# A change to a kernel

A Trainium2 kernel in raw Bass. Each change is traced through the code before it is run; then its result is given, and at the end why.

## The inputs

The reference program's inputs, by name, type and shape:

~~~text
x: float32 [8, 128, 512]
ctx_4096: float32 [8, 128, 512]
mask_1x1xSxS2_bk0: bool [1, 1, 128, 128]
mask_Bx1x4096_ff1: float32 [8, 1, 512]
L0_xattn_Wq: float32 [512, 4096]
L0_xattn_Wk: float32 [512, 1024]
L0_xattn_Wv: float32 [512, 1024]
L0_xattn_Wo: float32 [4096, 512]
L0_ffn_gate_t: int32 [1792, 512]
L0_ffn_up_t: int32 [1792, 512]
L0_ffn_down_t: int32 [512, 1792]
L0_ffn_gate_s: float32 [1792]
L0_ffn_up_s: float32 [1792]
L0_ffn_down_s: float32 [512]
L1_xattn_Wq: float32 [64, 128]
L1_xattn_bq: float32 [64]
L1_xattn_Wk: float32 [64, 128]
L1_xattn_bk: float32 [64]
L1_xattn_Wv: float32 [64, 128]
L1_xattn_bv: float32 [64]
L1_xattn_Wo: float32 [128, 64]
L1_xattn_bo: float32 [128]
L1_ffn_W: float32 [512, 512]
L1_ffn_bias: float32 [512]
L1_ffn_A: float32 [16, 16, 512]
L1_ffn_Bf: float32 [16, 512, 16]
L1_ffn_coeffs: float32 [16]
L1_ffn_scales: float32 [16]
~~~

## The kernel

This version passes the check below. Parts that the changes do not touch are left out, as marked.

~~~python
from contextlib import ExitStack
import concourse.bass as bass
from concourse import mybir
F32 = mybir.dt.float32
F32R = mybir.dt.float32r
F16 = mybir.dt.float16
I32 = mybir.dt.int32
U8 = mybir.dt.uint8
ALU = mybir.AluOpType
ACT = mybir.ActivationFunctionType
AX = mybir.AxisListType
P = 128
B, S, D = 8, 128, 512
KT = D // P
NH, NKV = 32, 8
G = NH // NKV
DH = 128
HB = 4
HR = HB * S
# ... lines 20 to 23 left out
def raw(ap):
    return ap.bitcast(F32)
# ... lines 26 to 52 left out
def prepare(nc, io, mem):
    with ExitStack() as ctx:
        sb = lambda name, shape, dt: ctx.enter_context(nc.sbuf_tensor(name, shape, dt))
        sem = stage_semaphores(nc, ctx, "prep_")
        mask_keys = sb("mask_keys", [P, S], U8)
        allowed = sb("allowed", [P, S], F32)
        ones = sb("ones", [P, P], F32)
        keep = sb("keep", [P, S], F32)
        empty = sb("empty", [P, S], F32)
        count_ps = ctx.enter_context(nc.psum_tensor("count_ps", [P, S], F32))
# ... lines 63 to 74 left out
        def _(pool):
# ... lines 76 to 78 left out
            nc.gpsimd.memset(raw(mem["pick"][:]), 0.0).then_inc(consts, 1)
            pool.wait_ge(consts, 4)
            nc.gpsimd.affine_select(out=mem["ident"][:], in_=mem["ident"][:], compare_op=ALU.not_equal,
                                    fill=1.0, base=0, pattern=[[-1, P]], channel_multiplier=1).then_inc(consts, 1)
            for b in range(HB):
                nc.gpsimd.memset(raw(mem["pick"][:, b, b:b + 1]), 1.0).then_inc(consts, 1)
# ... lines 85 to 92 left out
        def _(dve):
# ... lines 94 to 96 left out
            nc.vector.tensor_scalar(keep[:], count_ps[:], 0.0, None, ALU.is_gt).then_inc(step, 1)
            nc.vector.tensor_scalar(empty[:], count_ps[:], 0.0, None, ALU.is_equal).then_inc(step, 1)
            dve.wait_ge(step, 3)
            nc.vector.tensor_tensor(allowed[:], allowed[:], empty[:], ALU.add).then_inc(step, 1)
            dve.wait_ge(step, 4)
            nc.vector.tensor_scalar(mem["mask_bias"][:], allowed[:], 1.0, BIG, ALU.subtract, ALU.mult).then_inc(step, 1)
            dve.wait_ge(tab_in, 32)
            nc.vector.tensor_tensor(mem["cos_q"][:], mem["cos_k"][:], keep[:], ALU.mult).then_inc(step, 1)
            nc.vector.tensor_tensor(mem["sin_q"][:], mem["sin_k"][:], keep[:], ALU.mult).then_inc(step, 1)
# ... lines 106 to 113 stand in the diff
        sem = stage_semaphores(nc, ctx, "l0_")
        ring = sb("ring", [P, RING, 512], F32)
        raw_k = sb("raw_k", [P, KT, DH], F32)
        ctxT = [sb(f"ctxT_{n}", [P, KT, HR], F32R) for n in ("hi", "lo")]
        xnT = [sb(f"xnT_{n}", [P, KT, HR], F32R) for n in ("hi", "lo")]
        v_all = sb("v_all", [P, HB, NKV * DH], F32)
        wa = [sb(f"wa_{n}", [P, KT, 512], F32R) for n in ("hi", "lo")]
        wo = [sb(f"wo_{n}", [P, G, D], F32R) for n in ("hi", "lo")]
        wk = [sb(f"wk_{n}", [P, KT, DH], F32R) for n in ("hi", "lo")]
        kT = [sb(f"kT_{n}", [P, HR], F32R) for n in ("hi", "lo")]
        qT = [sb(f"qT_{n}", [P, G, HR], F32R) for n in ("hi", "lo")]
        vg = [sb(f"vg_{n}", [P, HB, DH], F32R) for n in ("hi", "lo")]
        oT = [sb(f"oT_{n}", [P, HB, G * S], F32R) for n in ("hi", "lo")]
        o_raw = sb("o_raw", [P, HB, G * S], F32)
        rinv = sb("rinv", [P, HB, G * S], F32)
        sum_rows = sb("sum_rows", [HB, G * S], F32)
        SPREAD = HB * G * S // P
        spread = sb("spread", [P, SPREAD], F32)
        spread_inv = sb("spread_inv", [P, SPREAD], F32)
        prob = sb("prob", [P, 2, G * S], F32)
        pT = [sb(f"pT_{n}", [P, 2, G * S], F32R) for n in ("hi", "lo")]
        rope_a = sb("rope_a", [P, 2, HR], F32)
        rope_b = sb("rope_b", [P, 2, HR], F32)
        rinv_dram = nc.dram_tensor("rinv_dram", (HB, G * S), F32).ap()
        xn = o_raw
        proj_ps = [ps("proj0_ps"), ps("proj1_ps")]
        s_ps = [ps("s0_ps"), ps("s1_ps")]
        o_ps = ps("o_ps")
        sum_ps = ps("sum_ps")
# ... lines 143 to 167 stand in the diff
            with eng.Fori(1, NKV - 1) as g:
                body(g, False, False)
            body(NKV - 1, False, True)
        wq_d = io["Wq0"].rearrange("(k p) n -> p k n", p=P)
        wk_d = io["Wk0"].rearrange("(k p) n -> p k n", p=P)
        wv_d = io["Wv0"].rearrange("(k p) n -> p k n", p=P)
        wo_d = io["Wo0"].rearrange("(k p) n -> p k n", p=P)
# ... lines 175 to 193 stand in the diff
                sp.wait_ge(inv_done, head(g, 1, 1))
                sp.dma_start(rinv_dram.rearrange("b n -> (b n)").rearrange("(p c) -> p c", p=P), spread_inv[:]).then_inc(inv_out, 16)
                sp.wait_ge(inv_out, head(g, 16, 16))
                sp.dma_start(rinv[:].rearrange("p b n -> p (b n)"),
                             rinv_dram.rearrange("b n -> (b n)").rearrange("(o n) -> o n", o=1)
                             .to_broadcast([P, HB * G * S])).then_inc(rinv_in, 16)
            def body(g, first, last):
                if not first:
                    rinv_of(g - 1)
                if not last:
                    sp.wait_ge(wk_hi, head(g, 1, 1))
# ... lines 205 to 264 stand in the diff
            def wk_split(g):
                if not (isinstance(g, int) and g == 0):
                    act.wait_ge(k_mm, head(g, 1, 0))
                act.wait_ge(raw_k_in, head(g, 16, 16))
                nc.scalar.activation(wk[0][:], raw_k[:], ACT.Copy).then_inc(wk_hi, 1)
            wk_split(0)
# ... lines 271 to 277 stand in the diff
                act.wait_ge(k_full, head(g, 1, 1))
                if not (isinstance(g, int) and g == 0):
                    act.wait_ge(s_mm, head(g, HB, 0))
                nc.scalar.activation(kT[0][:], rope_a[:, 1, :], ACT.Copy).then_inc(k_hi, 1)
            keys_hi(0)
            def norm_hi(g, b):
                act.wait_ge(o_norm, head(g, HB, b + 1))
                nc.scalar.activation(oT[0][:, b, :], o_raw[:, b, :], ACT.Copy).then_inc(o_hi, 1)
            def body(g, first, last):
# ... lines 287 to 306 stand in the diff
                        act.wait_ge(p_lo, head(g, HB, b - 1))
                    nc.scalar.activation(prob[:, b % 2, :], s_ps[b % 2][:], ACT.Tanh, scale=TANH_SCALE).then_inc(s_tanh, 1)
                def exp(b):
                    act.wait_ge(s_masked, head(g, HB, b + 1))
                    nc.scalar.activation(prob[:, b % 2, :], prob[:, b % 2, :], ACT.Exp, scale=CAP).then_inc(p_exp, 1)
                    act.wait_ge(p_exp, head(g, HB, b + 1))
                    if not (first and b < 2):
                        act.wait_ge(o_mm, head(g, HB, b - 1))
                    nc.scalar.activation(pT[0][:, b % 2, :], prob[:, b % 2, :], ACT.Copy).then_inc(p_hi, 1)
                def out(b):
                    act.wait_ge(o_mm, head(g, HB, b + 1))
# ... lines 318 to 342 stand in the diff
                act.wait_ge(sum_mm, head(g, 1, 1))
                if not first:
# ... lines 345 to 353 stand in the diff
        def _(dve):
            for b in range(HB):
                nc.vector.tensor_scalar(xn[:, b:b + 1, :], mem["x_acc"][:, bass.ds(half * HB + b, 1), :],
                                        mem["mv"][:].rearrange("p b s -> p (b s)")[:, bass.ds((half * HB + b) * 2, 1)],
                                        mem["rstd"][:, bass.ds(half * HB + b, 1)], ALU.subtract, ALU.mult).then_inc(xn_done, 1)
            for b in range(HB):
                dve.wait_ge(xn_hi, once(b + 1, HB))
                nc.vector.tensor_tensor(xnT[1][:, :, b * S:(b + 1) * S], s_ps[b % 2][:].rearrange("p (k s) -> p k s", k=KT),
                                        raw(xnT[0][:, :, b * S:(b + 1) * S]), ALU.subtract).then_inc(xn_lo, 1)
# ... lines 363 to 381 stand in the diff
                    dve.wait_ge(inv_out, head(g, 16, 0))
                nc.vector.reciprocal(spread_inv[:], spread[:]).then_inc(inv_done, 1)
            def rotary(slot, src, cos, sin, done):
                a = rope_a[:, slot, :].rearrange("p (b t) -> p b t", b=HB)
                r = rope_b[:, slot, :].rearrange("p (b t) -> p b t", b=HB)
                s = src[:].rearrange("p (b t) -> p b t", b=HB)
                wide = lambda t, lo, hi: t[lo:hi, :].unsqueeze(1).to_broadcast([hi - lo, HB, S])
# ... lines 389 to 394 stand in the diff
                nc.vector.tensor_tensor(o_raw[:, b, :], o_raw[:, b, :], rinv[:, b, :], ALU.mult).then_inc(o_norm, 1)
            def norm_lo(g, b):
                dve.wait_ge(o_hi, head(g, HB, b + 1))
                nc.vector.tensor_tensor(oT[1][:, b, :], o_raw[:, b, :], raw(oT[0][:, b, :]), ALU.subtract).then_inc(o_lo, 1)
            def add_y(g, b):
                dve.wait_ge(y_mm, head(g, HB, b + 1))
                nc.vector.tensor_tensor(mem["x_acc"][:, bass.ds(half * HB + b, 1), :], mem["x_acc"][:, bass.ds(half * HB + b, 1), :],
                                        y_ps[b % 2][:].unsqueeze(1), ALU.add).then_inc(y_add, 1)
            def keys(g):
                dve.wait_ge(k_mm, head(g, 1, 1))
                if not (isinstance(g, int) and g == 0):
                    dve.wait_ge(q_lo, head(g, G, 0))
                rotary(1, k_ps, mem["cos_k"], mem["sin_k"], k_mul)
            def keys_add(g):
                dve.wait_ge(k_mul, head(g, 1, 1))
                nc.vector.tensor_tensor(rope_a[:, 1, :], rope_a[:, 1, :], rope_b[:, 1, :], ALU.add).then_inc(k_full, 1)
            def keys_lo(g):
                dve.wait_ge(k_hi, head(g, 1, 1))
                nc.vector.tensor_tensor(kT[1][:], rope_a[:, 1, :], raw(kT[0][:]), ALU.subtract).then_inc(k_lo, 1)
            keys(0)
            keys_add(0)
            keys_lo(0)
            def body(g, first, last):
                def queries(h):
                    dve.wait_ge(q_mm, head(g, G, h + 1))
                    if h >= 2:
# ... lines 421 to 427 stand in the diff
                def weights_lo(b):
                    dve.wait_ge(p_hi, head(g, HB, b + 1))
                    nc.vector.tensor_tensor(pT[1][:, b % 2, :], prob[:, b % 2, :], raw(pT[0][:, b % 2, :]), ALU.subtract).then_inc(p_lo, 1)
                if not first:
                    reciprocal(g - 1)
                queries(0)
                if not first:
                    dve.wait_ge(o_mm, head(g, HB, 0))
                else:
                    dve.wait_ge(v_out, once(8, 8))
                nc.vector.tensor_scalar(vg[0][:], v_all[:, :, bass.ds(g * DH, DH)], 1.0, None, ALU.mult).then_inc(vg_hi, 1)
                queries(1)
                queries_lo(0)
                dve.wait_ge(vg_hi, head(g, 1, 1))
                nc.vector.tensor_tensor(vg[1][:], v_all[:, :, bass.ds(g * DH, DH)], raw(vg[0][:]), ALU.subtract).then_inc(vg_lo, 1)
                queries(2)
                queries_lo(1)
# ... lines 445 to 478 stand in the diff
            for b in range(HB):
                norm(g, b)
            for b in range(HB):
                norm_lo(g, b)
            for b in range(HB):
                add_y(g, b)
        @block.tensor
        def _(pe):
            def product(out, w, x, wsl, xsl):
                n = 0
                for k in range(KT):
                    for a, c in split_passes(w[0], w[1], x[0], x[1]):
                        last = nc.tensor.matmul(out, wsl(a, k), xsl(c, k), start=(n == 0), stop=(n == 3 * KT - 1))
                        n += 1
                return last
            for b in range(HB):
                pe.wait_ge(xn_done, once(b + 1, HB))
                if b >= 2:
                    pe.wait_ge(xn_lo, once(b - 1, HB))
                for k in range(KT):
# ... lines 499 to 506 stand in the diff
                    product(proj_ps[b % 2][:], ctxT, (wa, wo)[c], lambda a, k: a[:, k, b * S:(b + 1) * S], lambda a, k: a[:, k, :]).then_inc(v_mm, 1)
# ... lines 508 to 515 stand in the diff
                for h in range(G):
                    for a, c in split_passes(oT[0], oT[1], wo[0], wo[1]):
                        last_mm = nc.tensor.matmul(y_ps[b % 2][:], a[:, b, h * S:(h + 1) * S], c[:, h, :],
                                                   start=(n == 0), stop=(n == 3 * G - 1))
                        n += 1
                last_mm.then_inc(y_mm, 1)
            def keys(g):
                pe.wait_ge(wk_lo, head(g, 1, 1))
                if not (isinstance(g, int) and g <= 1):
                    pe.wait_ge(y_add, head(g - 1, HB, 0))
                product(k_ps[:], wk, ctxT, lambda a, k: a[:, k, :], lambda a, k: a[:, k, :]).then_inc(k_mm, 1)
# ... lines 527 to 537 stand in the diff
                def scores(b):
                    if b == 0:
                        pe.wait_ge(k_lo, head(g, 1, 1))
                        pe.wait_ge(q_lo, head(g, G, G))
                    if b >= 2 or not first:
                        pe.wait_ge(s_tanh, head(g, HB, b - 1))
                    for n, (a, c) in enumerate(split_passes(kT[0], kT[1], qT[0], qT[1])):
                        last = nc.tensor.matmul(s_ps[b % 2][:], a[:, b * S:(b + 1) * S], c[:, :, b * S:(b + 1) * S],
                                                start=(n == 0), stop=(n == 2))
                    last.then_inc(s_mm, 1)
                def outputs(b):
                    pe.wait_ge(p_lo, head(g, HB, b + 1))
# ... lines 550 to 583 left out
            for b in range(HB):
                y_of(NKV - 1, b, False, True)
def normalised_columns(nc, mem, xn, xnT, banks, sem):
    ln_sems = [sem(n) for n in ("stat", "aggr", "eps_added", "rstd_done")]
    xn_done, xn_tr, xn_hi, xn_lo = (sem(n) for n in ("xn_done", "xn_tr", "xn_hi", "xn_lo"))
    ln_vector, ln_pool = row_statistics(nc, mem, ln_sems, lambda dve, b: None)
    columns = lambda part, b: part[:, :, b * S:(b + 1) * S]
    bank = lambda b: banks[b % 2][:].rearrange("p (k s) -> p k s", k=KT)
    def vector(dve):
        ln_vector(dve)
        dve.wait_ge(ln_sems[3], 1)
        def lo(b):
            dve.wait_ge(xn_hi, b + 1)
            nc.vector.tensor_tensor(columns(xnT[1], b), bank(b), raw(columns(xnT[0], b)), ALU.subtract).then_inc(xn_lo, 1)
        for b in range(B):
            nc.vector.tensor_scalar(xn[:, b, :], mem["x_acc"][:, b, :], mem["mv"][:, b, 0:1], mem["rstd"][:, b:b + 1],
                                    ALU.subtract, ALU.mult).then_inc(xn_done, 1)
# ... lines 601 to 604 left out
    def scalar(act):
        for b in range(B):
            act.wait_ge(xn_tr, b + 1)
            nc.scalar.activation(columns(xnT[0], b), bank(b), ACT.Copy).then_inc(xn_hi, 1)
    def tensor(pe):
        for b in range(B):
            pe.wait_ge(xn_done, b + 1)
            if b >= 2:
                pe.wait_ge(xn_lo, b - 1)
            for k in range(KT):
                last = nc.tensor.transpose(banks[b % 2][:, k * S:(k + 1) * S], xn[:, b, k * P:(k + 1) * P], mem["ident"][:])
            last.then_inc(xn_tr, 1)
    return vector, ln_pool, scalar, tensor, xn_lo
# ... lines 618 to 620 left out
def layer0_ffn(nc, io, mem):
    with ExitStack() as ctx:
        sb = lambda name, shape, dt=F32: ctx.enter_context(nc.sbuf_tensor(f"ffn_{name}", shape, dt))
        ps = lambda name: ctx.enter_context(nc.psum_tensor(f"ffn_{name}", [P, 512], F32))
        sem = stage_semaphores(nc, ctx, "ffn_")
        FW = FG * P
        xnT = [sb(f"xnT_{n}", [P, KT, B * S], F32R) for n in ("hi", "lo")]
        w_raw = {"gate": sb("gate_raw", [P, KT, FW], I32), "up": sb("up_raw", [P, KT, FW], I32), "down": sb("down_raw", [P, FG, D], I32)}
        w = {n: [sb(f"{n}_{part}", list(w_raw[n].shape), F32R) for part in ("hi", "lo")] for n in w_raw}
        y_acc = sb("y_acc", [P, B, D])
        hT = [sb(f"hT_{n}", [P, FG, B * S], F32R) for n in ("hi", "lo")]
        silu = sb("silu", [P, 2, HR])
        hidden = sb("hidden", [P, 2, HR])
# ... lines 634 to 638 left out
        vector_ln, pool_ln, scalar_ln, tensor_ln, xn_lo = normalised_columns(nc, mem, xn, xnT, y_ps, sem)
# ... lines 640 to 642 left out
        (scales_in, down_s_in, now_set, gu_mm, silu_done, h_full, h_hi, h_lo, y_mm, y_add, y_scaled, cleared) = [sem(n) for n in (
            "scales_in down_s_in now_set gu_mm silu_done h_full h_hi h_lo y_mm y_add y_scaled cleared").split()]
# ... lines 645 to 654 left out
        def _(sp):
# ... lines 656 to 659 left out
            sp.dma_start(down_s[:], io["down_s"].rearrange("(o n) -> o n", o=1).to_broadcast([P, D])).then_inc(down_s_in, 16)
            with sp.Fori(0, NG - 1) as i:
                for name, src in (("gate", gate_d[:, :, bass.ds(i * FW + FW, FW)]), ("up", up_d[:, :, bass.ds(i * FW + FW, FW)]),
                                  ("down", down_d[:, bass.ds(i * FG + FG, FG), :])):
                    sp.wait_ge(w_lo[name], i + 1)
                    sp.dma_start(w_raw[name][:], src).then_inc(w_in[name], 16)
        @block.gpsimd
        def _(pool):
            pool_ln(pool)
            pool.wait_ge(xn_lo, B)
            nc.gpsimd.memset(y_acc[:], 0.0).then_inc(cleared, 1)
        @block.scalar
        def _(act):
            def split(name, i):
                act.wait_ge(w_in[name], i * 16 + 16)
                nc.scalar.activation(w[name][0][:], w_raw[name][:], ACT.Copy).then_inc(w_hi[name], 1)
# ... lines 676 to 679 left out
            def body(i, first, last):
# ... lines 681 to 687 left out
                def hi(n):
                    r, t = n // 2, n % 2
                    act.wait_ge(h_full, i * 4 + (n + 1))
                    if not first:
                        act.wait_ge(y_mm, i * B + (HB * (r + 1) - B))
                    nc.scalar.activation(hT[0][:, t, r * HR:(r + 1) * HR], hidden[:, n % 2, :], ACT.Copy).then_inc(h_hi, 1)
                gate(0)
                gate(1)
                hi(0)
                gate(2)
                hi(1)
                gate(3)
                hi(2)
                hi(3)
                if not last:
# ... lines 703 to 705 left out
                    act.wait_ge(y_mm, i * B + B)
# ... lines 707 to 709 left out
        def _(dve):
            def split(name, i):
                dve.wait_ge(w_hi[name], i + 1)
                nc.vector.tensor_tensor(w[name][1][:], w_raw[name][:], raw(w[name][0][:]), ALU.subtract).then_inc(w_lo[name], 1)
# ... lines 714 to 718 left out
            def body(i, first, last):
                nc.vector.tensor_scalar(now[:].unsqueeze(1), scales[:, bass.ds(i, 1), :] if not isinstance(i, int) else scales[:, i:i + 1, :],
                                        1.0, None, ALU.mult).then_inc(now_set, 1)
                dve.wait_ge(now_set, i + 1)
                def product(n):
# ... lines 724 to 727 left out
                    nc.vector.scalar_tensor_tensor(hidden[:, n % 2, :], up_ps[n % 2][:], now[:, FG + t:FG + t + 1], silu[:, n % 2, :],
                                                   ALU.mult, ALU.mult).then_inc(h_full, 1)
                def lo(n):
                    r, t = n // 2, n % 2
                    dve.wait_ge(h_hi, i * 4 + (n + 1))
                    nc.vector.tensor_tensor(hT[1][:, t, r * HR:(r + 1) * HR], hidden[:, n % 2, :],
                                            raw(hT[0][:, t, r * HR:(r + 1) * HR]), ALU.subtract).then_inc(h_lo, 1)
# ... lines 735 to 747 left out
                for b in range(B):
                    dve.wait_ge(y_mm, i * B + (b + 1))
# ... lines 750 to 755 left out
            for b in range(B):
                nc.vector.tensor_tensor(y_acc[:, b, :], y_acc[:, b, :], down_s[:], ALU.mult).then_inc(y_scaled, 1)
# ... lines 758 to 761 left out
        def _(pe):
            tensor_ln(pe)
            def body(i, first, last):
                pe.wait_ge(w_lo["gate"], i + 1)
                pe.wait_ge(w_lo["up"], i + 1)
                if first:
                    pe.wait_ge(xn_lo, B)
                for n in range(4):
# ... lines 770 to 772 left out
                    for name, bank in (("gate", gate_ps), ("up", up_ps)):
                        m = 0
                        for k in range(KT):
                            for a, c in split_passes(w[name][0], w[name][1], xnT[0], xnT[1]):
                                last_mm = nc.tensor.matmul(bank[n % 2][:], a[:, k, t * P:(t + 1) * P], c[:, k, r * HR:(r + 1) * HR],
# ... lines 778 to 781 left out
                for b in range(B):
# ... lines 783 to 787 left out
                    for t in range(FG):
                        for a, c in split_passes(hT[0], hT[1], w["down"][0], w["down"][1]):
                            last_mm = nc.tensor.matmul(y_ps[b % 2][:], a[:, t, b * S:(b + 1) * S], c[:, t, :],
                                                       start=(m == 0), stop=(m == 3 * FG - 1))
                            m += 1
                    last_mm.then_inc(y_mm, 1)
# ... lines 794 to 801 left out
def layer1_attention(nc, io, mem):
    with ExitStack() as ctx:
        sb = lambda name, shape, dt=F32: ctx.enter_context(nc.sbuf_tensor(f"att_{name}", shape, dt))
        ps = lambda name, shape, dt=F32: ctx.enter_context(nc.psum_tensor(f"att_{name}", shape, dt))
# ... lines 806 to 808 left out
        ctx_s = [sb(f"ctx_{n}", [P, D], F32R) for n in ("hi", "lo")]
        xn = sb("xn", [P, 1, D])
        xn_s = [sb(f"xn_{n}", [P, D], F32R) for n in ("hi", "lo")]
# ... lines 812 to 814 left out
        qk_s = [sb(f"qk_{n}", [P, 4, P], F32R) for n in ("hi", "lo")]
        wv_raw = sb("wv_raw", [P, E1])
        wv_s = [sb(f"wv_{n}", [P, E1], F32R) for n in ("hi", "lo")]
# ... lines 818 to 821 left out
        q_full = sb("q_full", [P, 2, D])
# ... lines 823 to 831 left out
        prob_s = [sb(f"prob_{n}", [P, 2, H1, P], F16) for n in ("hi", "lo")]
        pT = [sb(f"pT_{n}", [P, 2, H1, P], F16) for n in ("hi", "lo")]
# ... lines 834 to 854 left out
        def _(sp):
# ... lines 856 to 858 left out
            sp.dma_start(bv[:], io["bv1"].rearrange("(o n) -> o n", o=1).to_broadcast([P, E1])).then_inc(w_in, 16)
            sp.dma_start(own[:], io["own"]).then_inc(w_in, 16)
            sp.dma_start(ctx_raw[:], io["ctx"][0]).then_inc(ctx_in, 16)
            sp.dma_start(mem["seen_all"][:].rearrange("p b n -> p (b n)"),
                         io["key_mask"].rearrange("b o n -> (b o n)").rearrange("(o n) -> o n", o=1).to_broadcast([P, B * D])).then_inc(seen_in, 16)
            with sp.Fori(0, B - 1) as b:
                sp.wait_ge(ctx_lo, b + 1)
                sp.dma_start(ctx_raw[:].unsqueeze(1), io["ctx"].rearrange("b d s -> d b s")[:, bass.ds(b + 1, 1), :]).then_inc(ctx_in, 16)
        @block.gpsimd
        def _(pool):
# ... lines 869 to 872 left out
            def body(b, first):
                pool.wait_ge(ctx_hi, b + 1)
                nc.gpsimd.tensor_tensor(ctx_s[1][:], ctx_raw[:], raw(ctx_s[0][:]), ALU.subtract).then_inc(ctx_lo, 1)
                pool.wait_ge(v1, b + 1)
                nc.gpsimd.tensor_tensor(v_rest[:], v_full[:], vT[:, :, :, 0:DH1], ALU.subtract).then_inc(rest, 1)
                pool.wait_ge(v2, b + 1)
                nc.gpsimd.tensor_tensor(v_rest[:], v_rest[:], vT[:, :, :, DH1:2 * DH1], ALU.subtract).then_inc(rest, 1)
                pool.wait_ge(k_lo, b + 1)
                pool.wait_ge(k_mask, b + 1)
                if not first:
                    pool.wait_ge(s_mm, b * NP)
# ... lines 884 to 888 left out
                for p in range(NP):
                    pool.wait_ge(p_hi, b * NP + (p + 1))
                    nc.gpsimd.tensor_tensor(prob_s[1][:, p % 2], prob[:, p % 2], prob_s[0][:, p % 2], ALU.subtract).then_inc(p_lo, 1)
            batches(pool, body)
        @block.scalar
        def _(act):
            act.wait_ge(wide, 2)
            nc.scalar.activation(qk_s[0][:], qk_wide[:].rearrange("p a t e -> p a (t e)"), ACT.Copy).then_inc(wide_hi, 1)
            nc.scalar.activation(wv_s[0][:], wv_raw[:], ACT.Copy).then_inc(wv_hi, 1)
            def body(b, first):
                act.wait_ge(ctx_in, b * 16 + 16)
                if not first:
                    act.wait_ge(v_mm, b)
                nc.scalar.activation(ctx_s[0][:], ctx_raw[:], ACT.Copy).then_inc(ctx_hi, 1)
# ... lines 903 to 905 left out
                nc.scalar.activation(xn_s[0][:], xn[:, 0, :], ACT.Copy).then_inc(xn_hi, 1)
                for g in range(2):
                    act.wait_ge(q_mm, b * 2 + (g + 1))
                    if not first:
                        act.wait_ge(s_mm, b * NP)
                        act.wait_ge(q_lo, b)
                    nc.scalar.activation(q_full[:, g, :], sc_ps[0][:, g, :], ACT.Identity, bias=bias[:, g:g + 1]).then_inc(q_out, 1)
                    nc.scalar.activation(q_s[:, g, :], sc_ps[0][:, g, :], ACT.Identity, bias=bias[:, g:g + 1]).then_inc(q_hi, 1)
# ... lines 914 to 917 left out
                nc.scalar.activation(k_s[:], k_full[:], ACT.Copy).then_inc(k_hi, 1)
# ... lines 919 to 921 left out
                nc.scalar.activation(vT[:, :, :, 0:DH1], v_full[:], ACT.Copy).then_inc(v1, 1)
                act.wait_ge(rest, b * 2 + 1)
                nc.scalar.activation(vT[:, :, :, DH1:2 * DH1], v_rest[:], ACT.Copy).then_inc(v2, 1)
                act.wait_ge(rest, b * 2 + 2)
                nc.scalar.activation(vT[:, :, :, 2 * DH1:3 * DH1], v_rest[:], ACT.Copy).then_inc(v3, 1)
                def exp(p):
                    act.wait_ge(s_sub, b * NP + (p + 1))
                    nc.scalar.activation(prob[:, p % 2], prob[:, p % 2], ACT.Exp, scale=DH1 ** -0.5).then_inc(p_exp, 1)
                    act.wait_ge(p_exp, b * NP + (p + 1))
                    if p >= 2 or not first:
                        act.wait_ge(t_mm, b * NP + (p - 1))
                    nc.scalar.activation(prob_s[0][:, p % 2], prob[:, p % 2], ACT.Copy).then_inc(p_hi, 1)
                def turned(p):
# ... lines 935 to 937 left out
                    nc.scalar.activation(pT[0][:, p % 2], t_ps[0][:], ACT.Copy).then_inc(t_hi, 1)
# ... lines 939 to 945 left out
        def _(dve):
# ... lines 947 to 949 left out
            for n in range(2):
                nc.vector.tensor_copy(qk_wide[:, 2 * n:2 * n + 2, 0:3, :],
                                      qk_raw[:, n, :].rearrange("p (g e) -> p g e", g=2).unsqueeze(2).to_broadcast([P, 2, 3, 32])).then_inc(wide, 1)
            dve.wait_ge(wide_hi, 1)
            nc.vector.tensor_tensor(qk_s[1][:], qk_wide[:].rearrange("p a t e -> p a (t e)"), raw(qk_s[0][:]), ALU.subtract).then_inc(wide_lo, 1)
            dve.wait_ge(wv_hi, 1)
            nc.vector.tensor_tensor(wv_s[1][:], wv_raw[:], raw(wv_s[0][:]), ALU.subtract).then_inc(wv_lo, 1)
            dve.wait_ge(ln_sems[3], 1)
            dve.wait_ge(seen_in, 16)
            def body(b, first):
                at = bass.ds(b, 1)
                if not first:
                    dve.wait_ge(xn_lo, b)
                    dve.wait_ge(k_mask, b)
                nc.vector.tensor_scalar(xn[:], mem["x_acc"][:, at, :], mem["mv"][:].rearrange("p b s -> p (b s)")[:, bass.ds(b * 2, 1)],
                                        mem["rstd"][:, at], ALU.subtract, ALU.mult).then_inc(xn_full, 1)
                nc.vector.tensor_scalar(seen[:].unsqueeze(1), mem["seen_all"][:, at, :], 0.0, None, ALU.is_gt).then_inc(is_seen, 1)
                dve.wait_ge(xn_hi, b + 1)
                nc.vector.tensor_tensor(xn_s[1][:], xn[:, 0, :], raw(xn_s[0][:]), ALU.subtract).then_inc(xn_lo, 1)
                dve.wait_ge(is_seen, b + 1)
                for g in range(2):
                    dve.wait_ge(k_mm, b * 2 + (g + 1))
                    nc.vector.scalar_tensor_tensor(k_full[:, g, :], sc_ps[1][:, g, :], bias[:, 2 + g:3 + g], seen[:], ALU.add, ALU.mult).then_inc(k_out, 1)
                dve.wait_ge(v_mm, b + 1)
                if not first:
                    dve.wait_ge(v3, b)
                nc.vector.tensor_tensor(v_full[:], v_ps.rearrange("p (a h c) -> p a h c", a=NP, h=H1),
                                        bv[:].rearrange("p (h c) -> p h c", h=H1).unsqueeze(1).to_broadcast([P, NP, H1, DH1]), ALU.add).then_inc(v_out, 1)
                dve.wait_ge(q_hi, b * 2 + 2)
                nc.vector.tensor_tensor(q_s[64:96], q_full[64:96], raw(q_s[64:96]), ALU.subtract).then_inc(q_lo, 1)
                dve.wait_ge(k_hi, b + 1)
                nc.vector.tensor_tensor(k_s[32:64], k_full[32:64], raw(k_s[32:64]), ALU.subtract).then_inc(k_lo, 1)
                nc.vector.tensor_scalar(k_s[96:128], seen[96:128].unsqueeze(1).to_broadcast([32, 2, D]), 1.0,
                                        own[96:128, HG:HG + 1], ALU.subtract, ALU.mult).then_inc(k_mask, 1)
# ... lines 984 to 990 left out
                def centre(p):
                    dve.wait_ge(s_mm, b * NP + (p + 1))
# ... lines 993 to 997 left out
                    if p >= 2 or not first:
                        dve.wait_ge(p_lo, b * NP + (p - 1))
                    nc.vector.tensor_tensor(prob[:, p % 2], scores, top[:, p % 2, :].unsqueeze(2).to_broadcast([P, H1, P]),
                                            ALU.subtract).then_inc(s_sub, 1)
# ... lines 1002 to 1087 left out
def layer1_rest(nc, io, mem, out):
    NE = 2
    with ExitStack() as ctx:
        sb = lambda name, shape, dt=F32: ctx.enter_context(nc.sbuf_tensor(f"rest_{name}", shape, dt))
        ps = lambda name: ctx.enter_context(nc.psum_tensor(f"rest_{name}", [P, 512], F32))
        sem = stage_semaphores(nc, ctx, "rest_")
        wo_raw = sb("wo_raw", [E1, P])
        wo_s = [sb(f"wo_{n}", [E1, P], F32R) for n in ("hi", "lo")]
        bo = sb("bo", [P, 1])
        gelu = sb("gelu", [E1, 2, D])
        gelu_s = [sb(f"gelu_{n}", [E1, 2, D], F32R) for n in ("hi", "lo")]
        masked = sb("masked", [P, 2, D])
        a_raw = sb("a_raw", [P, NE, D])
        a_s = [sb(f"a_{n}", [P, NE, D], F32R) for n in ("hi", "lo")]
        b_raw = sb("b_raw", [P, NE, D])
        b_s = [sb(f"b_{n}", [P, NE, D], F32R) for n in ("hi", "lo")]
# ... lines 1104 to 1106 left out
        w1_s = [sb(f"w1_{n}", [P, KT, D], F32R) for n in ("hi", "lo")]
        bias = sb("bias", [P, D])
        xn = sb("xn", [P, B, D])
        xnT = [sb(f"xnT_{n}", [P, KT, B * S], F32R) for n in ("hi", "lo")]
# ... lines 1111 to 1114 left out
        vector_ln, pool_ln, scalar_ln, tensor_ln, xn_lo = normalised_columns(nc, mem, xn, xnT, tr_ps, sem)
# ... lines 1116 to 1254 left out
        mem = {
            "x_acc": sb("x_acc", [P, B, D]),
            "cos_k": sb("cos_k", [P, S]), "sin_k": sb("sin_k", [P, S]),
            "cos_q": sb("cos_q", [P, S]), "sin_q": sb("sin_q", [P, S]),
            "mask_bias": sb("mask_bias", [P, S]), "ident": sb("ident", [P, P]),
            "minus_half": sb("minus_half", [P, B]), "pick": sb("pick", [P, HB, P], F32R),
# ... lines 1261 to 1284 left out
def kernel(**inputs):
# ... lines 1286 to 1317 left out
    io = {n: nc.dram_tensor(f"in_{n}", a.shape, mybir.dt.from_np(a.dtype), kind="ExternalInput").ap()
# ... lines 1319 to 1323 left out
~~~

## The check

Each version is built for the chip and then run in the instruction-level simulator with its race detector on. The run must end, and the outputs must be finite and agree with the reference within bounds. A version can fail by a data race, a semaphore race, a deadlock, NaN or inf, wrong values, a read of memory that it has not written, or a refusal by the build. The simulator fills memory that was never written with NaN and refuses most reads of bytes that still belong to an earlier tile.

## Change 1, to the kernel above

~~~diff
--- before.py
+++ after.py
@@ -106,8 +106,8 @@
             ln_vector(dve)
 def layer0_attention(nc, io, mem):
     RING = 4
-    CTX, WV0, WV1, WQ0, LOOP = 0, 4, 8, 12, 16
-    PIECES = LOOP + 8 * NKV - 4
+    FILLS = 4 * (NKV + 1)
+    USES = 3 + 2 * NKV
     with ExitStack() as ctx:
         sb = lambda name, shape, dt: ctx.enter_context(nc.sbuf_tensor(name, shape, dt))
         ps = lambda name, shape=[P, 512]: ctx.enter_context(nc.psum_tensor(name, shape, F32))
@@ -143,25 +143,22 @@
         y_ps = [ps("y0_ps"), ps("y1_ps")]
         k_ps = y_ps[1]
         ring_in = [sem(f"ring_in{i}") for i in range(RING)]
-        (raw_k_in, piece_hi, piece_lo, xn_done, xn_tr, xn_hi, xn_lo,
+        (raw_k_in, ctx_hi, ctx_lo, wa_hi, wa_lo, wo_hi, wo_lo, xn_done, xn_tr, xn_hi, xn_lo,
          v_mm, v_out, k_mm, k_mul, k_full, k_hi, k_lo, wk_hi, wk_lo, vg_hi, vg_lo,
-         q_mm, q_mul, q_full, q_hi, q_lo, s_mm, s_tanh, s_masked, p_exp, p_hi, p_lo,
+         q_mm, q_mul, q_shift, q_sin, q_full, q_hi, q_lo, s_mm, s_tanh, s_masked, p_exp, p_hi, p_lo,
          o_mm, sum_mm, o_out, sum_out, spread_in, inv_done, inv_out, rinv_in, o_norm, o_hi, o_lo, y_mm, y_add) = [
             sem(n) for n in (
-                "raw_k_in piece_hi piece_lo xn_done xn_tr xn_hi xn_lo "
+                "raw_k_in ctx_hi ctx_lo wa_hi wa_lo wo_hi wo_lo xn_done xn_tr xn_hi xn_lo "
                 "v_mm v_out k_mm k_mul k_full k_hi k_lo wk_hi wk_lo vg_hi vg_lo "
-                "q_mm q_mul q_full q_hi q_lo s_mm s_tanh s_masked p_exp p_hi p_lo "
+                "q_mm q_mul q_shift q_sin q_full q_hi q_lo s_mm s_tanh s_masked p_exp p_hi p_lo "
                 "o_mm sum_mm o_out sum_out spread_in inv_done inv_out rinv_in o_norm o_hi o_lo y_mm y_add").split()]
         half = ctx.enter_context(nc.Fori(0, B // HB))
         def once(n, per):
             return half * per + n
         def head(g, per, n):
             return half * (NKV * per) + g * per + n
-        def wq_pieces(g, j):
-            return once(WQ0 + j + 1, PIECES) if isinstance(g, int) and g == 0 else half * PIECES + g * 8 + (LOOP - 8 + j + 1)
-        def wo_pieces(g, j):
-            last = isinstance(g, int) and g == NKV - 1
-            return half * PIECES + g * 8 + ((LOOP if last else LOOP + 4) + j + 1)
+        def fill(g, n):
+            return half * FILLS + 4 * g + (4 + n)
         block = ctx.enter_context(nc.Block())
         def heads(eng, body):
             body(0, True, False)
@@ -175,19 +172,21 @@
         ctx_d = io["ctx_t"].rearrange("(k p) n -> p k n", p=P)
         @block.sync
         def _(sp):
-            def piece(src, slot, uses_before, free):
-                if free is not None:
-                    sp.wait_ge(piece_hi, free)
-                    sp.wait_ge(piece_lo, free)
+            def piece(src, slot, before=None, done=None):
+                if before is not None:
+                    sp.wait_ge(before[0], done)
+                    sp.wait_ge(before[1], done)
                 sp.dma_start(ring[:, slot:slot + 1, :], src).then_inc(ring_in[slot], 16)
+            in_ctx, in_wa, in_wo = (ctx_hi, ctx_lo), (wa_hi, wa_lo), (wo_hi, wo_lo)
             for j in range(4):
-                piece(ctx_d[:, j:j + 1, bass.ds(half * HR, HR)], j, 0, None)
-            for c in range(2):
-                for j in range(4):
-                    piece(wv_d[:, j:j + 1, c * 512:(c + 1) * 512], j, 1 + c, once(4 * c + j + 1, PIECES))
+                piece(ctx_d[:, j:j + 1, bass.ds(half * HR, HR)], j)
+            for j in range(4):
+                piece(wv_d[:, j:j + 1, 0:512], j, in_ctx, once(j + 1, 4))
             sp.dma_start(raw_k[:], wk_d[:, :, 0:DH]).then_inc(raw_k_in, 16)
             for j in range(4):
-                piece(wq_d[:, j:j + 1, 0:512], j, 3, once(WV1 + j + 1, PIECES))
+                piece(wv_d[:, j:j + 1, 512:1024], j, in_wa, once(j + 1, FILLS))
+            for j in range(4):
+                piece(wq_d[:, j:j + 1, 0:512], j, in_wo, once(j + 1, FILLS))
             def rinv_of(g):
                 sp.wait_ge(sum_out, head(g, 1, 1))
                 sp.dma_start(spread[:], sum_rows[:].rearrange("b (r c) -> b r c", c=SPREAD)).then_inc(spread_in, 16)
@@ -205,60 +204,57 @@
                     sp.wait_ge(wk_lo, head(g, 1, 1))
                     sp.dma_start(raw_k[:], wk_d[:, :, bass.ds(g * DH + DH, DH)]).then_inc(raw_k_in, 16)
                     for j in range(4):
-                        free = once(WQ0 + j + 1, PIECES) if first else wo_pieces(g - 1, j)
-                        piece(wq_d[:, j:j + 1, bass.ds(g * 512 + 512, 512)], j, None, free)
+                        piece(wq_d[:, j:j + 1, bass.ds(g * 512 + 512, 512)], j, *((in_wa, fill(0, j + 1)) if first else (in_wo, fill(g - 1, j + 1))))
                 for j in range(4):
-                    free = wo_pieces(g - 1, j) if last else wq_pieces(g + 1, j)
-                    piece(wo_d[:, bass.ds(g * G + j, 1), :], j, None, free)
+                    piece(wo_d[:, bass.ds(g * G + j, 1), :], j, *((in_wo, fill(g - 1, j + 1)) if last else (in_wa, fill(g + 1, j + 1))))
             heads(sp, body)
             rinv_of(NKV - 1)
-        def slot_uses(nth):
-            return half * (16 * PIECES // RING) + nth * 16
-        def landed_wq(g):
-            return slot_uses(4) if isinstance(g, int) and g == 0 else half * (16 * PIECES // RING) + g * 32 + 48
+        def landed(nth, g=0):
+            return half * (16 * USES) + g * 32 + nth * 16
         def landed_wo(g, last):
-            return half * (16 * PIECES // RING) + g * 32 + (80 if last else 96)
+            return landed(5 if last else 6, g)
         @block.gpsimd
         def _(pool):
-            def lo_of(dst, j, landed, hi_count, free=()):
-                for s, v in free:
-                    pool.wait_ge(s, v)
-                pool.wait_ge(ring_in[j], landed)
-                pool.wait_ge(piece_hi, hi_count)
-                nc.gpsimd.tensor_tensor(dst[1][:, j, :], ring[:, j, :], raw(dst[0][:, j, :]), ALU.subtract).then_inc(piece_lo, 1)
+            def wq_lo(g, j):
+                pool.wait_ge(ring_in[j], landed(3, g))
+                pool.wait_ge(wa_hi, fill(g, j + 1))
+                nc.gpsimd.tensor_tensor(wa[1][:, j, :], ring[:, j, :], raw(wa[0][:, j, :]), ALU.subtract).then_inc(wa_lo, 1)
             def body(g, first, last):
                 for h in range(G):
-                    pool.wait_ge(q_mul, head(g, G, h + 1))
+                    pool.wait_ge(q_shift, head(g, G, h + 1))
+                    nc.gpsimd.tensor_tensor(rope_b[:, h % 2, :].rearrange("p (b t) -> p b t", b=HB),
+                                            rope_b[:, h % 2, :].rearrange("p (b t) -> p b t", b=HB),
+                                            mem["sin_q"][:].unsqueeze(1).to_broadcast([P, HB, S]), ALU.mult).then_inc(q_sin, 1)
+                    pool.wait_ge(q_sin, head(g, G, h + 1))
                     nc.gpsimd.tensor_tensor(rope_a[:, h % 2, :], rope_a[:, h % 2, :], rope_b[:, h % 2, :], ALU.add).then_inc(q_full, 1)
-                    if not first:
-                        lo_of(wo, h, landed_wo(g - 1, False), wo_pieces(g - 1, h))
+                if not last:
+                    wq_lo(g + 1, 0)
+                    wq_lo(g + 1, 1)
                 for b in range(HB):
                     pool.wait_ge(s_tanh, head(g, HB, b + 1))
                     nc.gpsimd.tensor_tensor(prob[:, b % 2, :].rearrange("p (h t) -> p h t", h=G),
                                             prob[:, b % 2, :].rearrange("p (h t) -> p h t", h=G),
                                             mem["mask_bias"][:].unsqueeze(1).to_broadcast([P, G, S]), ALU.add).then_inc(s_masked, 1)
-                    if not last:
-                        lo_of(wa, b, landed_wq(g + 1), wq_pieces(g + 1, b))
+                    if not last and b < 2:
+                        wq_lo(g + 1, 2 + b)
             heads(pool, body)
-            for j in range(4):
-                lo_of(wo, j, landed_wo(NKV - 1, True), wo_pieces(NKV - 1, j))
         @block.scalar
         def _(act):
-            def hi_of(dst, j, landed, free=()):
-                for s, v in free:
-                    act.wait_ge(s, v)
-                act.wait_ge(ring_in[j], landed)
-                nc.scalar.activation(dst[0][:, j, :], ring[:, j, :], ACT.Copy).then_inc(piece_hi, 1)
+            def hi_of(dst, done, j, use, free=None):
+                if free is not None:
+                    act.wait_ge(*free)
+                act.wait_ge(ring_in[j], use)
+                nc.scalar.activation(dst[0][:, j, :], ring[:, j, :], ACT.Copy).then_inc(done, 1)
             for b in range(HB):
                 act.wait_ge(xn_tr, once(b + 1, HB))
                 nc.scalar.activation(xnT[0][:, :, b * S:(b + 1) * S], s_ps[b % 2][:].rearrange("p (k s) -> p k s", k=KT),
                                      ACT.Copy).then_inc(xn_hi, 1)
             for j in range(4):
-                hi_of(ctxT, j, slot_uses(1))
+                hi_of(ctxT, ctx_hi, j, landed(1))
             for j in range(4):
-                hi_of(wa, j, slot_uses(2))
+                hi_of(wa, wa_hi, j, landed(2))
             for j in range(4):
-                hi_of(wo, j, slot_uses(3))
+                hi_of(wo, wo_hi, j, landed(3))
             def v_from(c, b):
                 act.wait_ge(v_mm, once(4 * c + b + 1, 8))
                 nc.scalar.activation(v_all[:, b, c * 512:(c + 1) * 512], proj_ps[b % 2][:], ACT.Copy).then_inc(v_out, 1)
@@ -271,7 +267,7 @@
             for b in range(HB):
                 v_from(0, b)
             for j in range(4):
-                hi_of(wa, j, slot_uses(4), [(v_mm, once(4, 8))])
+                hi_of(wa, wa_hi, j, landed(4), (v_mm, once(4, 8)))
             for b in range(HB):
                 v_from(1, b)
             def keys_hi(g):
@@ -287,20 +283,29 @@
                 def queries_hi(h):
                     act.wait_ge(q_full, head(g, G, h + 1))
                     nc.scalar.activation(qT[0][:, h, :], rope_a[:, h % 2, :], ACT.Copy).then_inc(q_hi, 1)
-                def wo_hi(h):
-                    hi_of(wo, h, landed_wo(g - 1, False))
-                for h in range(3):
-                    queries_hi(h)
-                    if not first:
-                        wo_hi(h)
-                if not first:
-                    wo_hi(3)
+                def shift(h):
+                    act.wait_ge(q_mul, head(g, G, h + 1))
+                    nc.scalar.activation(rope_b[0:64, h % 2, :], proj_ps[h % 2][64:128, :], ACT.Copy)
+                    nc.scalar.activation(rope_b[64:128, h % 2, :], proj_ps[h % 2][0:64, :], ACT.Copy).then_inc(q_shift, 1)
+                shift(0)
+                shift(1)
+                queries_hi(0)
+                shift(2)
+                queries_hi(1)
+                if not first:
                     norm_hi(g - 1, 0)
+                shift(3)
+                queries_hi(2)
+                if not first:
                     norm_hi(g - 1, 1)
                 queries_hi(3)
                 if not first:
                     norm_hi(g - 1, 2)
                     norm_hi(g - 1, 3)
+                if not last:
+                    wk_split(g + 1)
+                    for j in range(4):
+                        hi_of(wa, wa_hi, j, landed(3, g + 1), (q_mm, head(g, G, G)))
                 def tanh(b):
                     act.wait_ge(s_mm, head(g, HB, b + 1))
                     if not (first and b < 2):
@@ -318,25 +323,21 @@
                     if not first:
                         act.wait_ge(o_lo, head(g, HB, b + 1 - HB))
                     nc.scalar.activation(o_raw[:, b, :], o_ps[:], ACT.Copy).then_inc(o_out, 1)
-                def wq_hi(j):
-                    if not last:
-                        hi_of(wa, j, landed_wq(g + 1), [(q_mm, head(g, G, G))])
+                def split_wo(j):
+                    hi_of(wo, wo_hi, j, landed_wo(g, last), (v_mm, once(8, 8)) if first else (y_mm, head(g, HB, 0)))
                 tanh(0)
-                if not last:
-                    wk_split(g + 1)
                 tanh(1)
                 exp(0)
-                wq_hi(0)
                 tanh(2)
                 exp(1)
-                wq_hi(1)
+                split_wo(0)
                 out(0)
                 tanh(3)
                 exp(2)
-                wq_hi(2)
+                split_wo(1)
                 out(1)
                 exp(3)
-                wq_hi(3)
+                split_wo(2)
                 if not last:
                     keys_hi(g + 1)
                 out(2)
@@ -345,9 +346,8 @@
                     act.wait_ge(spread_in, head(g, 16, 0))
                 nc.scalar.activation(sum_rows[:], sum_ps[0:HB, :], ACT.Copy).then_inc(sum_out, 1)
                 out(3)
+                split_wo(3)
             heads(act, body)
-            for j in range(4):
-                hi_of(wo, j, landed_wo(NKV - 1, True), [(y_mm, head(NKV - 1, HB, 0))])
             for b in range(HB):
                 norm_hi(NKV - 1, b)
         @block.vector
@@ -363,19 +363,19 @@
             def wk_lo_of(g):
                 dve.wait_ge(wk_hi, head(g, 1, 1))
                 nc.vector.tensor_tensor(wk[1][:], raw_k[:], raw(wk[0][:]), ALU.subtract).then_inc(wk_lo, 1)
-            def lo_of(dst, j, landed, hi_count):
-                dve.wait_ge(ring_in[j], landed)
-                dve.wait_ge(piece_hi, hi_count)
-                nc.vector.tensor_tensor(dst[1][:, j, :], ring[:, j, :], raw(dst[0][:, j, :]), ALU.subtract).then_inc(piece_lo, 1)
+            def lo_of(dst, hi, done, j, use, count):
+                dve.wait_ge(ring_in[j], use)
+                dve.wait_ge(hi, count)
+                nc.vector.tensor_tensor(dst[1][:, j, :], ring[:, j, :], raw(dst[0][:, j, :]), ALU.subtract).then_inc(done, 1)
             for j in range(4):
-                lo_of(ctxT, j, slot_uses(1), once(CTX + j + 1, PIECES))
+                lo_of(ctxT, ctx_hi, ctx_lo, j, landed(1), once(j + 1, 4))
             for j in range(4):
-                lo_of(wa, j, slot_uses(2), once(WV0 + j + 1, PIECES))
+                lo_of(wa, wa_hi, wa_lo, j, landed(2), once(j + 1, FILLS))
             for j in range(4):
-                lo_of(wo, j, slot_uses(3), once(WV1 + j + 1, PIECES))
+                lo_of(wo, wo_hi, wo_lo, j, landed(3), once(j + 1, FILLS))
             wk_lo_of(0)
             for j in range(4):
-                lo_of(wa, j, slot_uses(4), once(WQ0 + j + 1, PIECES))
+                lo_of(wa, wa_hi, wa_lo, j, landed(4), fill(0, j + 1))
             def reciprocal(g):
                 dve.wait_ge(spread_in, head(g, 16, 16))
                 if not (isinstance(g, int) and g == 0):
@@ -389,6 +389,10 @@
                 nc.vector.tensor_tensor(a, s, wide(cos, 0, P), ALU.mult)
                 nc.vector.tensor_tensor(r[0:64], s[64:128], wide(sin, 0, 64), ALU.mult)
                 nc.vector.tensor_tensor(r[64:128], s[0:64], wide(sin, 64, 128), ALU.mult).then_inc(done, 1)
+            def cosine(h):
+                nc.vector.tensor_tensor(rope_a[:, h % 2, :].rearrange("p (b t) -> p b t", b=HB),
+                                        proj_ps[h % 2][:].rearrange("p (b t) -> p b t", b=HB),
+                                        mem["cos_q"][:].unsqueeze(1).to_broadcast([P, HB, S]), ALU.mult).then_inc(q_mul, 1)
             def norm(g, b):
                 dve.wait_ge(rinv_in, head(g, 16, 16))
                 dve.wait_ge(o_out, head(g, HB, b + 1))
@@ -421,7 +425,7 @@
                         dve.wait_ge(q_lo, head(g, G, h - 1))
                     elif h == 1:
                         dve.wait_ge(k_lo, head(g, 1, 1))
-                    rotary(h % 2, proj_ps[h % 2], mem["cos_q"], mem["sin_q"], q_mul)
+                    cosine(h)
                 def queries_lo(h):
                     dve.wait_ge(q_hi, head(g, G, h + 1))
                     nc.vector.tensor_tensor(qT[1][:, h, :], rope_a[:, h % 2, :], raw(qT[0][:, h, :]), ALU.subtract).then_inc(q_lo, 1)
@@ -445,34 +449,40 @@
                 if not first:
                     norm(g - 1, 0)
                     norm(g - 1, 1)
-                    norm_lo(g - 1, 0)
                 queries(3)
                 queries_lo(2)
                 if not first:
+                    norm_lo(g - 1, 0)
+                    norm(g - 1, 2)
                     norm_lo(g - 1, 1)
-                    norm(g - 1, 2)
                     norm(g - 1, 3)
                 queries_lo(3)
                 if not first:
                     norm_lo(g - 1, 2)
                     norm_lo(g - 1, 3)
+                    add_y(g - 1, 0)
                 if not last:
                     wk_lo_of(g + 1)
                 if not first:
-                    add_y(g - 1, 0)
                     add_y(g - 1, 1)
                     add_y(g - 1, 2)
                     add_y(g - 1, 3)
+                def split_wo(j):
+                    lo_of(wo, wo_hi, wo_lo, j, landed_wo(g, last), fill(g, j + 1))
                 weights_lo(0)
                 weights_lo(1)
+                split_wo(0)
                 if not last:
                     keys(g + 1)
                 weights_lo(2)
+                split_wo(1)
                 if not last:
                     keys_add(g + 1)
                 weights_lo(3)
+                split_wo(2)
                 if not last:
                     keys_lo(g + 1)
+                split_wo(3)
             heads(dve, body)
             g = NKV - 1
             reciprocal(g)
@@ -499,8 +509,8 @@
                     last = nc.tensor.transpose(s_ps[b % 2][:, k * S:(k + 1) * S], xn[:, b, k * P:(k + 1) * P], mem["ident"][:])
                 last.then_inc(xn_tr, 1)
             for c in range(2):
-                pe.wait_ge(piece_hi, once(WV0 + 4 * c + 4, PIECES))
-                pe.wait_ge(piece_lo, once(WV0 + 4 * c + 4, PIECES))
+                pe.wait_ge((wa_hi, wo_hi)[c], once(4, FILLS))
+                pe.wait_ge((wa_lo, wo_lo)[c], once(4, FILLS))
                 for b in range(HB):
                     if 4 * c + b >= 2:
                         pe.wait_ge(v_out, once(4 * c + b - 1, 8))
@@ -508,8 +518,8 @@
             def y_of(g, b, first, last):
                 pe.wait_ge(o_lo, head(g, HB, b + 1))
                 if b == 0:
-                    pe.wait_ge(piece_hi, wo_pieces(g, 3))
-                    pe.wait_ge(piece_lo, wo_pieces(g, 3))
+                    pe.wait_ge(wo_hi, fill(g, 4))
+                    pe.wait_ge(wo_lo, fill(g, 4))
                 if b >= 2:
                     pe.wait_ge(y_add, head(g, HB, b - 1))
                 n = 0
@@ -527,11 +537,11 @@
             keys(0)
             pe.wait_ge(xn_lo, once(HB, HB))
             def body(g, first, last):
-                pe.wait_ge(piece_hi, wq_pieces(g, 3))
-                pe.wait_ge(piece_lo, wq_pieces(g, 3))
+                pe.wait_ge(wa_hi, fill(g, 4))
+                pe.wait_ge(wa_lo, fill(g, 4))
                 for h in range(G):
                     if h >= 2 or not first:
-                        pe.wait_ge(q_mul, head(g, G, h - 1))
+                        pe.wait_ge(q_shift, head(g, G, h - 1))
                     else:
                         pe.wait_ge(v_out, once(7 + h, 8))
                     product(proj_ps[h % 2][:], wa, xnT, lambda a, k: a[:, k, h * DH:(h + 1) * DH], lambda a, k: a[:, k, :]).then_inc(q_mm, 1)
~~~

### Trace

1. Hunks in order.
- Constants: `PIECES` goes; `FILLS = 4 * (NKV + 1)` = 36 and `USES = 3 + 2 * NKV` = 19 come in.
- Semaphores: `piece_hi/lo` become `ctx_*`, `wa_*`, `wo_*`; `q_shift` and `q_sin` are new; `fill` replaces `wq_pieces`/`wo_pieces`.
- Sync: `piece` takes a semaphore pair and a count; ring slots 0..3.
- Pool: `wq_lo`, plus a sin multiply in place on `rope_b`; the `wo` lo work leaves Pool.
- Scalar: `shift(h)` copies `proj_ps` halves to `rope_b`; `wk_split` and the `wa` hi fills move before `tanh(0)`; `split_wo` sits among the `exp`/`out` calls.
- Vector: `cosine(h)` replaces `rotary` for queries; norms and `add_y` are reordered; `split_wo` is added.
- Tensor: waits renamed; reuse of `proj_ps` now waits on `q_shift`.

2. Ring counts. Per slot the uses are ctx 1, wv0 2, wv1 3, wq0 4, then wq1 5, wo0 6, wq2 7, wo1 8, up to wq7 17, wo6 18, wo7 19. `landed(3, 1)` = 32+48 = 80 = 5·16. `landed(6, 0)` = 96 = 6·16. Middle trip g=3: wq4 is `landed(3, 4)` = 176 = 11·16 and wo3 is `landed(6, 3)` = 192 = 12·16. Last: `landed(5, 7)` = 304 = 19·16. The half stride is 16·19 = 304, which matches.

3. Fill counts. `wa` takes wv0 and wq0..wq7, 9·4 = 36. `wo` takes wv1 and wo0..wo7, also 36. `fill(0, 1)` = 5 is the first wq0 piece; `fill(7, 4)` = 36. `ctx_hi/lo` step by 4 per half and are waited with `once(j + 1, 4)`. All agree.

4. Can a DMA overwrite a ring slot still being read? wv0 waits ctx hi and lo; wv1 waits `in_wa, once(j + 1, FILLS)`; wq0 waits `in_wo`. In the loop, wq1 waits `in_wa, fill(0, j+1)`; wq(g+1) waits `in_wo, fill(g-1, j+1)`, whose data is that slot's previous content; wo(g) waits `in_wa, fill(g+1, j+1)`; wo7 follows wo6 and waits `in_wo, fill(6, j+1)`. Both readers are covered each time. Each wait also comes after a reader that saw the full multiple of 16, so two DMAs never share one `ring_in` count in flight.

5. `wa_lo` has two incrementers: Vector for counts 1..8, Pool from 9. Can Pool's ninth overtake Vector's eighth and satisfy `pe.wait_ge(wa_lo, fill(0, 4))` = 8 wrongly? Pool waits `wa_hi` ≥ `fill(1, 1)` = 9. Scalar makes that only after `(q_mm, head(0, G, G))` = 4, and those matmuls follow PE's wait for 8. The increments are ordered. `wo_lo` is Vector's alone. Half 1 starts in a new pass through the block.

6. Reuse of weight tiles. wv1 lies in `wo`, shape [P, 4, 512] for both, read by `(wa, wo)[c]`. Later `wo` hi waits `y_mm ≥ 4g`, all heads through g-1. wq0 waits `v_mm` 4; later `wa` hi waits all four `q_mm`. Each lo write waits for its hi, so it inherits the same release.

7. `proj_ps` sharing. Vector's `cosine(h)` reads the bank and increments `q_mul`; Scalar's `shift(h)` waits `q_mul ≥ 4g+h+1`, so the two do not read one bank together. PE for h=2 waits `q_shift ≥ 4g+1`, the shift of h=0. At the next head h=0 waits 4g+3, the shift of h=2, and h=1 waits 4g+4, the shift of h=3. The PSUM page's bank × quadrant collision is avoided.

8. Only the second copy in `shift` increments. Does `q_shift` cover the first? The Trainium skill's PSUM page calls the ScalarE queue strict FIFO and says that an increment attached to an engine instruction fires on completion. Both copies are ScalarE engine instructions, so the second's completion follows the first's. `rotary` has the same form on Vector with three operations, but the FIFO statement is what closes this.

9. `rope_b` reuse. `shift(2)` follows `queries_hi(0)`, which waited `q_full` 1, so Pool's add has finished with slot 0. `shift(3)` follows `queries_hi(1)`. `shift(0)` at the next head follows `queries_hi(2)`. Slot 1 is shared with keys: `queries(1)` waits `k_lo`, which follows `keys_add`, and `shift(1)` waits that `q_mul`. In the other direction `keys(g+1)` waits `q_lo` = 4(g+1), after every add. On Pool the in-place multiply waits `q_shift`, and the add waits `q_sin ≥ 4g+h+1`.

10. Values and operands. Old: `r[0:64] = s[64:128] * sin[0:64]`. New: the same half is copied, then multiplied by `sin_q` on its own partition, so the product is the same. Pool touches SBUF only. The copies move 64 fp32 partitions between starts 64 and 0; the Trainium skill states no rule that ScalarE's input and output starts must match, and Vector's `rotary` form shows only Vector. This is a small open point, as is `4 * g` in `fill` with a loop register on the right: printed code writes `g * per`.

11. Deadlock, queries phase with g ≥ 1. Scalar: shift 0, 1, hi 0, shift 2, hi 1, `norm_hi` 0, shift 3, hi 2, `norm_hi` 1, hi 3, `norm_hi` 2, 3. Vector: queries 0, 1, lo 0, queries 2, lo 1, norm 0, 1, queries 3, lo 2, `norm_lo` 0, norm 2, `norm_lo` 1, norm 3, lo 3, `norm_lo` 2, 3, `add_y` 0. `norm_hi` 0 needs norm 0, which needs hi 1, already issued. Shift 3 needs queries 3 and `q_mm` 4, which needs `q_shift` 2. `norm_lo` 1 needs `norm_hi` 1, ahead of hi 3. No cycle.

12. Deadlock, fills before `tanh(0)`. `wk_split(g+1)` needs `raw_k`, sent after `wk_hi/lo` g+1 from the previous body. wq(g+1) needs wo(g-1) split, finished at the end of body g-1. Sync's earlier `rinv_of(g-1)` needs Vector's `reciprocal`, first in its body. Pool's `wq_lo` 2 and 3 come after masks 0 and 1, needing only tanh 0 and 1, while Scalar first asks for wo(g) after `exp(1)`.

13. Deadlock, scores phase. Scalar: `exp(1)`, `split_wo(0)`, `out(0)`, `tanh(3)`, `exp(2)`, `split_wo(1)`, `out(1)`, `exp(3)`, `split_wo(2)`, `keys_hi`. Vector: lo 0, 1, split 0, keys, lo 2, split 1, `keys_add`, lo 3, split 2, `keys_lo`, split 3. `keys_hi` needs `keys_add`, behind split 1 only. `split_wo(0)` needs `y_mm` 4g; Vector's `add_y` calls already precede `weights_lo(0)`, so PE must issue those products before `outputs(0)`. PE's exact placement is left out, but no new edge crosses it. Scalar's split 3 follows `out(3)`, which needs `p_lo` 4, issued before Vector's split 3.

14. Semaphore total: 48 names plus 4 ring, 52, against the 256 on the core, of which some are reserved; the internals of `stage_semaphores` are left out. SBUF tensors are unchanged.

15. Weighing. No certain fault was met. The riskiest new access is Scalar's read of `proj_ps[h % 2]` beside Vector and PE, closed by `act.wait_ge(q_mul, head(g, G, h + 1))` and `pe.wait_ge(q_shift, head(g, G, h - 1))`. What remains is the unseen PE middle and the two build points of step 10. The forecast is a pass.

Verdict before the run: it passes the check (chance of passing: 84 in 100).

### Result

The version passed the check.

## Why change 1 passed

A near version failed with a data race:

~~~text
PsumBankConflict: PSUM bank conflict (core 0): DVE READ(proj0_ps) and the earlier Activation READ(proj0_ps) both use PSUM bank 0, partitions 0-31, and nothing orders them: the earlier instruction is Activation instruction #32 and engine DVE is only synchronized with Activation instructions through #30.
Prior Instruction I-766 : ACT Activation out=[dt.float32@rope_b_set+65536:[[1024, 64], [1, 512]]] in=[dt.float32@proj0_ps_set:[[512, 64], [1, 512]], 0, 1, 0] func=ActivationFunctionType.Copy  update:S[l0_q_shift]++1
[cut]
~~~

From that version to this one:

~~~diff
--- before.py
+++ after.py
@@ -227,5 +227,4 @@
                                             mem["sin_q"][:].unsqueeze(1).to_broadcast([P, HB, S]), ALU.mult).then_inc(q_sin, 1)
                     pool.wait_ge(q_sin, head(g, G, h + 1))
-                    pool.wait_ge(q_mul, head(g, G, h + 1))
                     nc.gpsimd.tensor_tensor(rope_a[:, h % 2, :], rope_a[:, h % 2, :], rope_b[:, h % 2, :], ALU.add).then_inc(q_full, 1)
                 if not last:
@@ -286,5 +285,5 @@
                     nc.scalar.activation(qT[0][:, h, :], rope_a[:, h % 2, :], ACT.Copy).then_inc(q_hi, 1)
                 def shift(h):
-                    act.wait_ge(q_mm, head(g, G, h + 1))
+                    act.wait_ge(q_mul, head(g, G, h + 1))
                     nc.scalar.activation(rope_b[0:64, h % 2, :], proj_ps[h % 2][64:128, :], ACT.Copy)
                     nc.scalar.activation(rope_b[64:128, h % 2, :], proj_ps[h % 2][0:64, :], ACT.Copy).then_inc(q_shift, 1)
@@ -543,5 +542,4 @@
                 for h in range(G):
                     if h >= 2 or not first:
-                        pe.wait_ge(q_mul, head(g, G, h - 1))
                         pe.wait_ge(q_shift, head(g, G, h - 1))
                     else:
~~~

The new Scalar read of a query bank was the easiest place to break. `cosine(h)` on Vector and both copies of `shift(h)` on Scalar read `proj_ps[h % 2]` once PE has filled it. This version orders them with `act.wait_ge(q_mul, head(g, G, h + 1))`: `q_mul` is raised by `cosine(h)`, so Scalar starts only after Vector has finished reading.

The near version had `act.wait_ge(q_mm, head(g, G, h + 1))` there. That orders Scalar only behind the matmuls, as Vector already was, and leaves the two readers side by side. The message says so: "DVE READ(proj0_ps)" against "Activation READ(proj0_ps)", bank 0, partitions 0-31. I-766 writes `rope_b` from offset 65536, which is 64 rows of 1024, and reads `proj0_ps` from its first partition. It raises `l0_q_shift`, so it is the second copy of a slot 0 `shift`. The DVE reader is likely `cosine` of an even head; the message does not name its line.

The deciding rule is in the message and in the Trainium skill's PSUM page: two engines may not use one bank and quadrant at once, reads against reads included. The next write by PE stays ordered through `pe.wait_ge(q_shift, head(g, G, h - 1))`, since each `q_shift` follows its `q_mul`.

The trace in hindsight. The forecast was right. Step 7 decided it: it names the pair of readers and both waits, and step 15 ranks this access as the riskiest. One false detail, in step 13: "behind split 1 only". Vector's `keys_add(g + 1)` stands behind `split_wo(0)`, `keys(g + 1)`, `weights_lo(2)` and `split_wo(1)`. Scalar issues the matching splits and `exp(2)` before `keys_hi(g + 1)`, so no cycle follows. The 48 names plus 4 ring semaphores, and 304 = 19·16, recount correctly. The result settles step 10's doubts for the build and simulator: the partition-shifting Scalar copies and `4 * g`. A chip was not run. Step 13's placement of PE's `y_of` products rested on left-out lines; the run ended without deadlock.

To carry over. When a second engine begins to read a PSUM bank that another engine reads, check that one reader waits on the other's completion, not just on the matmul. Then check that the wait for the bank's next write covers the later reader.
